# A change to a kernel

A Trainium2 kernel in raw Bass. Each change is traced through the code before it is run; then its result is given, and at the end why.

## The inputs

The reference program's inputs, by name, type and shape:

~~~text
x: float32 [100000, 48]
src: int32 [25000]
dst: int32 [25000]
edge_attr_40: float32 [25000, 40]
edge_weight: float32 [25000]
node_type_119: int32 [100000]
node_vec: float32 [100000]
L1_gnn_W1: float32 [48, 40]
L1_gnn_b1: float32 [48]
L1_gnn_W2: float32 [48, 48]
L1_gnn_b2: float32 [48]
L1_gnn_emb: float32 [119, 32]
L1_gnn_adaptW: float32 [32, 32]
L1_gnn_gamma: float32 [48]
L1_gnn_beta: float32 [48]
L2_gnn_weight: float32 [48, 48]
L2_gnn_bias: float32 [48]
L3_gnn_W: float32 [48, 48]
L3_gnn_b: float32 [48]
~~~

## The kernel

This version passes the check below. Parts that the changes do not touch are left out, as marked.

~~~python
import math
from contextlib import ExitStack, contextmanager
import concourse.bass as bass
from concourse import mybir
P = 128
N, E, D = 100000, 25000, 48
R, TYPES, EMB = 40, 119, 32
BATCH = 14
GROUP = 4
PAIRS = BATCH // 2
TILES = 196
CHUNKS = 56
C = 14
HALF = 7
NODES = P * CHUNKS * C
EDGES = TILES * P
DUMP = GROUP * P
ROWS = NODES + DUMP
TRIPS = 7
BATCHES, GROUPS, BLOCKS = 2, TILES // GROUP // TRIPS, TILES // HALF // TRIPS
BUFFERS = 4
BULK_TRIPS = CHUNKS // BUFFERS
SLOTS = CHUNKS // TRIPS
EPS = 1e-5
W = D + 1
DEG, MULT, TYPE, W0 = D, D + 1, D + 2, D + 4
AGG, TOT, W1 = D + 1, 2 * D + 1, 2 * D + 2
W2 = 2 * D + 1
assert C == BATCH
assert TILES == TRIPS * BATCHES * BATCH == TRIPS * GROUPS * GROUP and EDGES >= E
# ... lines 31 to 38 stand in the diff
NORM2 = [("square2", "ACT", 2), ("var2", "DVE", 2), ("root2", "ACT", 1)]
PARTS = [("rest", "DVE", 2), ("part0", "ACT", 1), ("part1", "ACT", 1)]
EDGE_STAGES = ([("message", "DVE", 2), *PARTS],
               [("load", "SP", 0), ("square", "ACT", 1), ("hot", "DVE", 2), ("turn hot", "PE", 2), ("copy hot", "ACT", 2),
# ... lines 43 to 46 left out
               [("sum", "DVE", 2), *NORM, ("scale", "DVE", 2), *product_stages("weight", "ACT"), *PARTS])
BULK_STAGES = ([],
               [("square", "ACT", 2), ("var", "DVE", 2), ("root", "ACT", 1), ("norm", "DVE", 2), ("store", "ACT", 1)],
               [("rescale", "DVE", 4), *NORM, ("norm", "DVE", 2), *product_stages("gamma", "DVE"), *NORM2,
# ... lines 51 to 56 stand in the diff
def order(streams):
    timed = []
    for start, kind, slot, stages in streams:
        for name, engine, cost in stages:
# ... lines 61 to 67 stand in the diff
def trip_order(layer):
# ... lines 69 to 75 stand in the diff
        streams += [((trip - length[0]) * u, "edge", u, EDGE_STAGES[layer]) for u in range(BATCHES)]
# ... lines 77 to 93 stand in the diff
        PRODUCTS[layer].index((kind, k, "turn " + of))
def slot_of_product(layer, kind, k, of):
    return PRODUCTS[layer].index((kind, k, "turn " + of)) % 2
def graph_layers(nc, x, node_mult, node_type, src_rows, dst_rows, src_tiles, dst_tiles, attr_t, weight_tiles,
                 w1_t, b1, w2_t, b2, emb, emb_t, adapt_t, gamma, beta, weight2, bias2, weight3, bias3, out):
    f32, i32, bf16 = mybir.dt.float32, mybir.dt.int32, mybir.dt.bfloat16
# ... lines 100 to 111 stand in the diff
        def sb(name, shape, dt=f32):
            return ctx.enter_context(nc.sbuf_tensor(name, shape, dt))
        def sem(name):
            return ctx.enter_context(nc.semaphore(name))
        def pair(name):
            return [sem(f"{name}_{u}") for u in range(2)]
        def per_buffer(name):
            return [sem(f"{name}_{u}") for u in range(BUFFERS)]
# ... lines 120 to 123 left out
        dump_row = sb("dump_row", [P, TILES])
        zeros = sb("zeros", [P, W1])
        eps = sb("eps", [P, 1])
        half_pi = sb("half_pi", [P, 1])
# ... lines 128 to 130 left out
        bias2_b = sb("bias2_b", [P, D])
        bias3_b = sb("bias3_b", [P, D])
# ... lines 133 to 140 left out
        emb_parts = sb("emb_parts", [TYPES, 3, EMB], bf16)
        adapted_parts = sb("adapted_parts", [TYPES, 3, EMB], bf16)
# ... lines 143 to 148 left out
        src_f = sb("src_f", [P, TILES])
        dst_f = sb("dst_f", [P, TILES])
        ew = sb("ew", [P, TILES])
        cw = sb("cw", [P, TILES])
        src_seen = sb("src_seen", [P, TILES])
        dst_seen = sb("dst_seen", [P, TILES])
        src_to = sb("src_to", [P, TILES], i32)
        dst_to = sb("dst_to", [P, TILES], i32)
        src_type = sb("src_type", [P, TILES])
# ... lines 158 to 169 left out
        logit = sb("logit", [P, 2, BATCH])
        gate_in = sb("gate_in", [P, 2, BATCH, D])
        emb_in = sb("emb_in", [P, 2, BATCH, EMB])
# ... lines 173 to 179 stand in the diff
        bin_ = sb("bin", [P, BUFFERS, C * W1])
        bout = sb("bout", [P, BUFFERS, C * W0])
        bdev = sb("bdev", [P, BUFFERS, C, D])
# ... lines 183 to 185 left out
        bfac = sb("bfac", [P, BUFFERS, C])
        attr_sb = [bsq[0:R, 2 * u:2 * u + 2, :, :].rearrange("p b c d -> p (b c d)")[:, 0:HALF * P] for u in range(2)]
        hidden = bdev[0:64, 0:2, :, :].rearrange("p b c d -> p (b c d)")[:, 0:HALF * P]
# ... lines 189 to 194 stand in the diff
        ps_turn, ps_prod = [flat[:, 0:1024], flat[:, 3072:4096]], flat[:, 1024:2048]
        ps_hidden = flat[:, 0:1024]
        ps_gate, ps_look = ps[:, 2, :], ps[:, 3, :]
# ... lines 198 to 201 left out
        s_const = sem("const_loaded")
        s_built = sem("const_built")
        s_iota = sem("iota_made")
        s_pool = sem("pool_step")
        s_ready = sem("edge_arrays_ready")
        s_centred = sem("weights_centred")
        s_adapt = sem("adapted_product")
        s_adapted = sem("adapted_ready")
        bulk_in, bulk_in2 = per_buffer("bulk_loaded"), per_buffer("bulk_loaded_sum")
        bulk_used, bulk_out, bulk_stored = per_buffer("bulk_used"), per_buffer("bulk_ready"), per_buffer("bulk_stored")
        attr_in = pair("attr_loaded")
# ... lines 213 to 218 stand in the diff
        s_counted = sem("keys_counted")
        s_same, s_summed, s_staged, s_added = sem("same_ready"), sem("sum_product"), sem("sum_staged"), sem("group_added")
        e_dev, e_sqd, e_var, e_std = pair("edge_state"), pair("edge_squared"), pair("edge_variance"), pair("edge_deviation")
# ... lines 222 to 224 left out
        s_step = sem("vector_step")
        s_hot, s_hott, s_hotc = sem("onehot_ready"), sem("onehot_turned"), sem("onehot_turned_copied")
        s_look, s_looked = sem("types_looked_up"), sem("lookup_taken")
        e_input, b_input = pair("edge_product_input"), per_buffer("bulk_product_input")
        s_turned, s_turnc = sem("input_turned"), sem("input_turned_copied")
        s_prod, s_taken = sem("product_ready"), sem("product_taken")
# ... lines 231 to 234 left out
        def _(sync):
# ... lines 236 to 269 left out
            def begin(k, i, table, first, of, width):
                for j in range(4):
                    n = SLOTS * C // 4
# ... lines 273 to 283 stand in the diff
                    .then_inc(s_zero[k], 16)
# ... lines 285 to 314 stand in the diff
                    for kind, k, stage, engine in ORDERS[layer]:
                        if kind not in kinds or engine != "SP":
# ... lines 317 to 322 stand in the diff
                            sync.dma_start(gate_in[:, k, :, :].rearrange("p t d -> p (t d)"),
                                           gates[:, bass.ds(at * (BATCH * D), BATCH * D)]).then_inc(side_in[k], 16)
                            sync.dma_start(emb_in[:, k, :, :].rearrange("p t d -> p (t d)"),
                                           src_emb[:, bass.ds(at * (BATCH * EMB), BATCH * EMB)]).then_inc(side_in[k], 16)
                        else:
                            u, ii, at = k % BUFFERS, SLOTS // BUFFERS * i + k // BUFFERS, bass.ds((SLOTS * i + k) * C, C)
                            sync.wait_ge(bulk_used[u], BULK_TRIPS * layer + ii + START)
                            if layer == 4:
                                for h, t in ((0, base3_c), (1, agg3_c)):
                                    sync.dma_start(bin_[:, u, h * C * D:(h + 1) * C * D].rearrange("p (c d) -> p c d", d=D),
                                                   t[:, at, :]).then_inc((bulk_in, bulk_in2)[h][u], 16)
                            else:
                                width = (0, W0, W1, W2)[layer]
                                sync.dma_start(bin_[:, u, 0:C * width].rearrange("p (c w) -> p c w", w=width),
                                               (None, table0_c, table1_c, table2_c)[layer][:, at, :]).then_inc(bulk_in[u], 16)
                if layer == 4:
# ... lines 339 to 355 stand in the diff
            def step(ins):
                steps[0] += 1
                ins.then_inc(s_pool, 1)
                pool.wait_ge(s_pool, steps[0])
# ... lines 360 to 363 left out
            pool.memset(zeros[:, :], 0.0).then_inc(s_built, 1)
            pool.wait_ge(s_built, 1)
            pool.dma_start(table0[NODES:ROWS, :].rearrange("(p c) w -> p c w", p=P),
                           zeros[:, 0:W0].rearrange("p (a w) -> p a w", a=1).to_broadcast([P, DUMP // P, W0]))\
                .then_inc(s_added, 16)
# ... lines 369 to 378 left out
            iota = seen_tmp[:, TYPES:TYPES + TILES].bitcast(i32)
            step(pool.iota(iota.rearrange("p (g j) -> p g j", j=GROUP), pattern=[[0, TILES // GROUP], [P, GROUP]],
                           base=NODES, channel_multiplier=1))
# ... lines 382 to 388 stand in the diff
                    pool.wait_ge(rows_used[u], TRIPS * layer + i + START)
                    pool.tensor_copy(row_index[:, u, :], key[:, bass.ds((2 * i + u) * BATCH, BATCH)]).then_inc(index_in[u], 1)
                    pool.wait_ge(index_in[u], TRIPS * layer + i + 1)
                    apart(pool)
                for k in ks:
                    pool.indirect_dma_start(
                        out=rows[:, u, k * width:(k + 1) * width], out_offset=None, in_=table,
                        in_offset=bass.IndirectOffsetOnAxis(ap=row_index[:, u, k:k + 1], axis=0),
                    ).then_inc(rows_in[u], 16)
            def group(layer, i, v):
                to = (table0, table1, table2, agg3)[layer]
                first = (0, AGG, AGG, 0)[layer]
                width = (W, W, D, D)[layer]
                g = GROUPS * TRIPS * layer + GROUPS * i + v
                pool.wait_ge(s_staged, g + 1 + START)
                pool.wait_ge(s_added, 16 * GROUP * g + START_DMA)
                apart(pool)
                for k in range(GROUP):
                    pool.indirect_dma_start(
                        out=to, out_offset=bass.IndirectOffsetOnAxis(ap=to_index[:, v % 2, k:k + 1], axis=0),
# ... lines 409 to 432 stand in the diff
                            continue
                        if kind == "group":
                            group(layer, i - 1, k)
                        elif k == 1:
                            pull(layer, i, 1, (2 * int(stage), 2 * int(stage) + 1))
                        elif not last:
                            pull(layer, i + 1, 0, (2 * int(stage), 2 * int(stage) + 1))
# ... lines 440 to 442 left out
                for v in range(GROUPS):
                    group(layer, TRIPS - 1, v)
        @block.scalar
        def _(act):
# ... lines 447 to 453 stand in the diff
            act.wait_ge(s_const, 16 * 18)
            def group(layer, i, v):
                g = GROUPS * TRIPS * layer + GROUPS * i + v
                width = (W, W, D, D)[layer]
                to = src_to if TO_SRC[layer] else dst_to
                act.wait_ge(s_summed, g + 1 + START)
                act.wait_ge(s_added, 16 * GROUP * (g - 1 if v else g) + START_DMA)
                act.activation(to_index[:, v % 2, :], to[:, bass.ds((GROUPS * i + v) * GROUP, GROUP)], ACT.Copy)
                act.activation(to_add[:, v % 2, 0:GROUP * width], ps_sum[v % 2][:, 0:GROUP * width], ACT.Copy)\
                    .then_inc(s_staged, 1)
            def gate(i, w):
                n = BLOCKS * i + w
                act.wait_ge(s_hpre, n + 1 + START)
                act.wait_ge(s_gpre, n + START)
                act.activation(hidden[0:D, :].rearrange("p (b n) -> p b n", b=2),
                               ps_hidden[0:D, :].rearrange("p (b n) -> p b n", b=2)[:, :, 0:HALF * P // 2],
                               ACT.Silu, bias=b1_sb[:, :]).then_inc(s_hid, 1)
                act.wait_ge(s_gpre, n + 1 + START)
                act.wait_ge(s_gstored, 16 * n + START_DMA)
                act.activation(gate_out, ps_gate[:, 0:HALF * D].rearrange("p (t d) -> p t d", d=D), ACT.Copy).then_inc(s_gate, 1)
                act.wait_ge(s_gate, n + 1 + START)
                act.dma_start(gates[:, bass.ds(n * (HALF * D), HALF * D)], gate_out.rearrange("p t d -> p (t d)"))\
                    .then_inc(s_gstored, 16)
# ... lines 477 to 487 left out
            def hot_copy(n):
                act.wait_ge(s_hott, n + 1 + START)
                act.wait_ge(s_look, n + START)
                act.activation(hot_turned[0:TYPES, :], ps_hot[0:TYPES, 0:BATCH * P], ACT.Copy).then_inc(s_hotc, 1)
# ... lines 492 to 527 left out
            def bulk(layer, i, j, stage):
# ... lines 529 to 542 left out
                elif stage == "store":
                    width = (0, D + 1, D + 1, D, D)[layer]
                    act.wait_ge(bulk_out[u], BULK_TRIPS * layer + ii + 1)
                    act.dma_start((None, table1_c, table2_c, base3_c, out_c)[layer][:, bass.ds((SLOTS * i + j) * C, C), 0:width],
                                  bout[:, u, 0:C * width].rearrange("p (c w) -> p c w", w=width)).then_inc(bulk_stored[u], 16)
# ... lines 548 to 578 stand in the diff
                        continue
                    if kind == "group":
                        group(layer, i - 1, k)
                    elif kind == "edge":
# ... lines 583 to 593 stand in the diff
                act.wait_ge(bulk_stored[u], 16 * BULK_TRIPS * 5 + START_DMA)
        @block.tensor
        def _(pe):
# ... lines 597 to 601 left out
            def gate(i, w):
                n = BLOCKS * i + w
                pe.wait_ge(attr_in[w % 2], 16 * (BLOCKS // 2 * i + w // 2 + 1))
                pe.wait_ge(s_hid, n + START)
                apart(pe)
                for k in range(2):
                    last = pe.matmul(ps_hidden[0:D, k * 512:k * 512 + HALF * P // 2], lhsT=w1_sb[:, :],
                                     rhs=attr_sb[w % 2][:, k * HALF * P // 2:(k + 1) * HALF * P // 2], start=True, stop=True)
                last.then_inc(s_hpre, 1)
                pe.wait_ge(s_hid, n + 1 + START)
                pe.wait_ge(s_gate, n + START)
                for k in range(HALF):
                    last = pe.matmul(ps_gate[:, k * D:(k + 1) * D], lhsT=hidden[0:D + 1, k * P:(k + 1) * P],
                                     rhs=w2_sb[:, :], start=True, stop=True)
                last.then_inc(s_gpre, 1)
            def group(layer, i, v):
# ... lines 618 to 624 left out
                for to in range(GROUP):
                    for of in range(GROUP):
                        for k in range(3):
                            last = pe.matmul(ps_sum[v % 2][:, to * width:(to + 1) * width],
# ... lines 629 to 633 left out
            def turn_hot(n):
                pe.wait_ge(s_hot, n + 1)
                pe.wait_ge(s_hotc, n + START)
                for t in range(BATCH):
                    last = pe.transpose(ps_hot[0:TYPES, t * P:(t + 1) * P], onehot[:, t, :], ident_b[:, :])
                last.then_inc(s_hott, 1)
            def look(n, table):
                pe.wait_ge(s_hotc, n + 1 + START)
                pe.wait_ge(s_looked, n + START)
                for t in range(BATCH):
                    for k in range(3):
                        last = pe.matmul(ps_look[:, t * EMB:(t + 1) * EMB], lhsT=hot_turned[0:TYPES, t * P:(t + 1) * P],
                                         rhs=table[:, k, :], start=(k == 0), stop=(k == 2))
                last.then_inc(s_look, 1)
            def turn(n, slot, of):
                if not isinstance(n, int) or n > 1:
                    pe.wait_ge(s_turnc, n - 1)
                for q in range(PAIRS):
                    last = pe.transpose(ps_turn[slot][0:2 * D, q * P:(q + 1) * P], of[:, q * 2 * D:(q + 1) * 2 * D], ident[:, :])
                last.then_inc(s_turned, 1)
            def product(n, slot, weights, rows_):
                pe.wait_ge(s_turnc, n + 1)
                pe.wait_ge(s_taken, n + START)
                for q in range(PAIRS):
# ... lines 658 to 685 stand in the diff
                        if stage == of:
                            if of == "gamma":
                                product(n, slot, wide_gamma, 2 * D + 1)
                            else:
                                product(n, slot, (wide2, wide3)[layer - 2], 2 * D)
                        elif kind == "edge":
                            pe.wait_ge(e_input[k], EDGE_INPUTS[layer] + (2 * i + (of == "weight") if layer == 2 else i) + 1)
                            turn(n, slot, edev[:, k, :, :].rearrange("p t d -> p (t d)"))
                        else:
# ... lines 695 to 705 stand in the diff
                base, k, i, per = 0, 0, None, 0
                def __call__(self, ins):
                    ins.then_inc(s_step, 1)
                    self.k += 1
                    done = self.base + self.k
                    dve.wait_ge(s_step, done if self.i is None else self.i * self.per + done)
            step = Steps()
            @contextmanager
            def loop(first, end, per):
                with dve.Fori(first, end) as i:
                    step.base, step.k, step.i, step.per = step.base + step.k - first * per, 0, i, per
                    yield i
                    assert step.k == per, step.k
                step.base, step.k, step.i = step.base + end * per, 0, None
# ... lines 720 to 770 left out
            for t, to in ((emb_sb, emb_parts), (adapted, adapted_parts)):
                step(dve.tensor_copy(to[:, 0, :], top_half(t[:, :])))
                step(dve.tensor_tensor(emb_rest[:, :], t[:, :], to[:, 0, :], ALU.subtract))
                step(dve.tensor_copy(to[:, 1, :], top_half(emb_rest[:, :])))
                step(dve.tensor_tensor(to[:, 2, :], emb_rest[:, :], to[:, 1, :], ALU.subtract))
            same_key = (dst_f, src_f, src_f, dst_f)
# ... lines 777 to 788 stand in the diff
                last.then_inc(s_counted, 1)
                dve.wait_ge(s_counted, g + 1 + START)
# ... lines 791 to 801 stand in the diff
                dve.wait_ge(s_hott, n + START)
                dve.tensor_tensor(onehot[:, :, :],
                                  type_iota[:, :].rearrange("p (a n) -> p a n", a=1).to_broadcast([P, BATCH, TYPES]),
                                  types.to_broadcast([P, BATCH, TYPES]), ALU.is_equal).then_inc(s_hot, 1)
# ... lines 806 to 821 left out
            def edge(layer, i, u, stage):
# ... lines 823 to 902 left out
            def bulk(layer, i, j, stage):
# ... lines 904 to 927 left out
                elif stage == "norm":
# ... lines 929 to 939 left out
                    else:
                        inverse(std, b_std[u], n, free)
                        to, signal = (dev, b_input[u]) if layer == 3 else (o, bulk_out[u])
                        dve.tensor_tensor(to, dev, over(std, C), ALU.mult).then_inc(signal, 1)
                elif stage == "take gamma":
                    m = product_number(layer, i, "bulk", j, "gamma")
                    dve.wait_ge(s_prod, m + 1)
                    dve.tensor_tensor(by_pair(sq), pairs(ps_prod), by_pair(row[:, :, 0:D]), ALU.add).then_inc(s_taken, 1)
                    dve.wait_ge(bulk_stored[u], 16 * done + START_DMA)
                    dve.wait_ge(s_taken, m + 1 + START)
                    dve.tensor_copy(o[:, :, D:D + 1], row[:, :, DEG:DEG + 1]).then_inc(b_dev[u], 1)
                elif stage == "norm2":
                    inverse(std, b_std[u], n + 1, free)
                    dve.tensor_tensor(o[:, :, 0:D], sq, over(std, C), ALU.mult).then_inc(bulk_out[u], 1)
                elif stage == "take weight":
                    m = product_number(layer, i, "bulk", j, "weight")
                    dve.wait_ge(bulk_stored[u], 16 * done + START_DMA)
                    dve.wait_ge(s_prod, m + 1)
                    scale = fac.rearrange("p (q k a) -> p q k a", k=2, a=1).to_broadcast([P, PAIRS, 2, D])
# ... lines 959 to 984 stand in the diff
                        continue
                    if kind == "group":
                        group(layer, i - 1, k)
                    elif kind == "edge":
# ... lines 989 to 999 stand in the diff
def kernel(x, src, dst, edge_attr_40, edge_weight, node_type_119, node_vec, L1_gnn_W1, L1_gnn_b1, L1_gnn_W2,
           L1_gnn_b2, L1_gnn_emb, L1_gnn_adaptW, L1_gnn_gamma, L1_gnn_beta, L2_gnn_weight, L2_gnn_bias,
           L3_gnn_W, L3_gnn_b):
# ... lines 1003 to 1020 left out
        "attr_t": t(padded(np.asarray(edge_attr_40), EDGES).T), "weight_tiles": tiles(padded(np.asarray(edge_weight), EDGES)),
# ... lines 1022 to 1033 left out
~~~

## The check

Each version is built for the chip and then run in the instruction-level simulator with its race detector on. The run must end, and the outputs must be finite and agree with the reference within bounds. A version can fail by a data race, a semaphore race, a deadlock, NaN or inf, wrong values, a read of memory that it has not written, or a refusal by the build. The simulator fills memory that was never written with NaN and refuses most reads of bytes that still belong to an earlier tile.

## Change 1, to the kernel above

~~~diff
--- before.py
+++ after.py
@@ -31,8 +31,8 @@
 assert NODES >= N + EDGES - E
 START, START_DMA = 1, 16
 TO_SRC = (0, 1, 1, 0)
-PER_FIRST, PER_GATHER0 = 4, 49
-PER = (0, 20, 42, 22, 0)
+PER_FIRST = 4
+PER = (57, 20, 42, 22, 0)
 def product_stages(of, taker):
     return [("turn " + of, "PE", 2.5), ("copy " + of, "ACT", 2), (of, "PE", 4), ("take " + of, taker, 2)]
 NORM = [("square", "ACT", 2), ("var", "DVE", 2), ("root", "ACT", 1)]
@@ -51,6 +51,7 @@
                 ("norm2", "DVE", 2), ("store", "ACT", 1)],
                [("sum", "DVE", 2), *NORM, ("norm", "DVE", 2), *product_stages("weight", "DVE"), ("store", "ACT", 1)],
                [("sum", "DVE", 2), *NORM, ("norm", "DVE", 2), ("store", "ACT", 1)])
+LOOK_STAGES = [("hot", "DVE", 2), ("turn hot", "PE", 2), ("copy hot", "ACT", 2), ("look", "PE", 6), ("store", "ACT", 0)]
 GROUP_STAGES = [("same", "DVE", 3), ("sums", "PE", 6), ("stage", "ACT", 3), ("add", "Pool", 0)]
 LOAD = 7
 EDGE_NORMS, BULK_NORMS, EDGE_INPUTS, BULK_INPUTS = (0, 0, 7, 21), (0, 0, 14, 42, 56), (0, 0, 0, 14), (0, 0, 0, 14)
@@ -61,7 +62,7 @@
             timed.append((start, len(timed), (kind, slot, name, engine)))
             start += cost
     return [x for _, _, x in sorted(timed)]
-def groups(trip, keys=1):
+def groups(trip):
     gap = (trip - 13) / (GROUPS - 1)
     return [(gap * v, "group", v, GROUP_STAGES) for v in range(GROUPS)] + \
         [(gap * v - LOAD, "group", v, [("keys", "SP", 0)]) for v in range(GROUPS)]
@@ -69,7 +70,14 @@
     trip = TRIP[layer]
     length = [sum(x[2] for x in stages[layer]) for stages in (EDGE_STAGES + ([],), BULK_STAGES)]
     streams = groups(trip) if layer < 4 else []
-    for j in range(SLOTS):
+    if layer == 0:
+        gap = (trip - 5) / GROUPS
+        for v in range(GROUPS):
+            streams += [(gap * v, "count", v, [("count", "DVE", 0)]), (gap * v - LOAD, "count", v, [("keys", "SP", 0)])]
+        streams += [(trip, "aim", 0, [("aim", "DVE", 0)])]
+        streams += [(trip / BLOCKS * w, "gate", w, [("gate", engine, 0) for engine in ("SP", "PE", "ACT")]) for w in range(BLOCKS)]
+        streams += [((trip - length[0]) * u + 4, "look", u, LOOK_STAGES) for u in range(BATCHES)]
+    for j in range(SLOTS if layer else 0):
         start = (trip - length[1]) / (SLOTS - 1) * j
         streams += [(start, "bulk", j, BULK_STAGES[layer]), (start - LOAD, "bulk", j, [("load", "SP", 0)])]
     if layer < 4:
@@ -77,17 +85,13 @@
         streams += [(start * trip, "pull", u, [(str(k), "Pool", 0.38 * trip / PAIRS) for k in range(PAIRS)])
                     for start, u in ((0, 1), (0.55, 0))]
     return order(streams)
-TRIP = (50, 55, 92, 75, 50)
-GATHER0 = order([(25 * u, "edge", u, EDGE_STAGES[0]) for u in range(BATCHES)]
-                + [(7 * v, "count", v, [("keys", "SP", 1), ("count", "DVE", 0)]) for v in range(GROUPS)]
-                + [(12 * w, "gate", w, [("gate", "all", 0)]) for w in range(BLOCKS)])
-SCATTER0 = order(groups(TRIP[0]) + [(25 * u, "look", u, [("hot", "DVE", 2), ("turn hot", "PE", 2), ("copy hot", "ACT", 2),
-                                                         ("look", "PE", 6), ("store", "ACT", 0)]) for u in range(BATCHES)])
-ORDERS = (None, *(trip_order(layer) for layer in (1, 2, 3, 4)))
-PRODUCTS = [[x[:3] for x in o or () if x[2] in ("turn gamma", "turn weight")] for o in ORDERS]
+TRIP = (60, 55, 92, 75, 50)
+ORDERS = [trip_order(layer) for layer in range(5)]
+FRESH, LATE = ("edge", "bulk", "count", "aim", "gate", "look"), ("group",)
+PRODUCTS = [[x[:3] for x in o if x[2] in ("turn gamma", "turn weight")] for o in ORDERS]
 for made, o in zip(PRODUCTS, ORDERS):
     for step_ in ("copy ", "", "take "):
-        assert [x[:3] for x in o or () if x[2] in (step_ + "gamma", step_ + "weight")] == \
+        assert [x[:3] for x in o if x[2] in (step_ + "gamma", step_ + "weight")] == \
             [(kind, k, x.replace("turn ", step_)) for kind, k, x in made]
 def product_number(layer, i, kind, k, of):
     return sum(TRIPS * len(PRODUCTS[a]) for a in range(layer)) + len(PRODUCTS[layer]) * i + \
@@ -100,12 +104,13 @@
     ALU, ACT, AX = mybir.AluOpType, mybir.ActivationFunctionType, mybir.AxisListType
     def dram(name, shape):
         return nc.dram_tensor(name, shape, f32, kind="Internal").ap()
+    rows0 = dram("rows0", [NODES, W0])
     table0, table1, table2 = dram("table0", [ROWS, W0]), dram("table1", [ROWS, W1]), dram("table2", [ROWS, W2])
     base3, agg3 = dram("base3", [NODES, D]), dram("agg3", [ROWS, D])
     gates, src_emb = dram("gates", [P, TILES * D]), dram("src_emb", [P, TILES * EMB])
     def by_chunk(t):
         return t[0:NODES, :].rearrange("(p c) w -> p c w", p=P)
-    x_c, table0_c, table1_c, table2_c = by_chunk(x), by_chunk(table0), by_chunk(table1), by_chunk(table2)
+    x_c, rows0_c, table0_c, table1_c, table2_c = by_chunk(x), by_chunk(rows0), by_chunk(table0), by_chunk(table1), by_chunk(table2)
     base3_c, agg3_c, out_c = by_chunk(base3), by_chunk(agg3), by_chunk(out)
     ctx = ExitStack()
     with ctx:
@@ -173,7 +178,7 @@
         onehot = sb("onehot", [P, BATCH, TYPES], bf16)
         hot_turned = sb("hot_turned", [P, BATCH * P], bf16)
         turned = sb("turned", [P, 2, PAIRS * P])
-        keyrow = sb("keyrow", [P, 2, 2, DUMP], i32)
+        keyrow = sb("keyrow", [P, 2, DUMP], i32)
         same = sb("same", [P, 2, GROUP, DUMP], bf16)
         to_add = sb("to_add", [P, 2, GROUP * W])
         to_index = sb("to_index", [P, 2, GROUP], i32)
@@ -189,6 +194,8 @@
         gate_out = bdev[:, 2, 0:HALF, :]
         looked = bdev[:, 3, :, 0:EMB]
         mult_in, type_in = rows[:, 0, 0:CHUNKS * C], rows[:, 1, 0:CHUNKS * C].bitcast(i32)
+        count_keys = bin_[:, :, :].rearrange("p b n -> p (b n)")[:, 0:4 * DUMP].bitcast(i32)\
+            .rearrange("p (s k n) -> p s k n", s=2, k=2)
         seen_tmp = edev[:, 0, :, :].rearrange("p b d -> p (b d)")
         ps = ctx.enter_context(nc.psum_tensor("ps", [P, 8, 512], f32))
         flat = ps[:, :, :].rearrange("p b n -> p (b n)")
@@ -213,6 +220,8 @@
         s_hpre, s_hid = sem("hidden_product"), sem("hidden_ready")
         s_gpre, s_gate, s_gstored = sem("gate_product"), sem("gate_ready"), sem("gate_stored")
         s_estored = sem("src_emb_stored")
+        s_copied = sem("table0_copied")
+        count_in = pair("count_keys_loaded")
         s_zero = [sem(f"sums_started_{k}") for k in range(4)]
         key_in, rows_in, rows_used, index_in = pair("keyrow_loaded"), pair("rows_gathered"), pair("rows_used"), pair("index_staged")
         side_in, side_used = pair("gate_and_emb_loaded"), pair("gate_and_emb_used")
@@ -273,11 +282,6 @@
                     sync.dma_start(by_chunk(table)[:, bass.ds((4 * i + j) * n, n), first:first + width],
                                    of[:, 0:width].rearrange("p (a w) -> p a w", a=1).to_broadcast([P, n, width]))\
                         .then_inc(s_zero[k], 16)
-            def keyrows(g, v, which):
-                for k in which:
-                    sync.dma_start(keyrow[:, v % 2, k, :],
-                                   (dst_rows, src_rows)[k][:, bass.ds(g * DUMP, DUMP)].to_broadcast([P, DUMP]))\
-                        .then_inc(key_in[v % 2], 16)
             def begin_dump(k, table, width):
                 sync.dma_start(table[NODES:ROWS, :].rearrange("(p c) w -> p c w", p=P),
                                zeros[:, 0:width].rearrange("p (a w) -> p a w", a=1).to_broadcast([P, DUMP // P, width]))\
@@ -285,30 +289,22 @@
             def group_keys(layer, i, v):
                 g = GROUPS * i + v
                 sync.wait_ge(s_same, (GROUPS * TRIPS * layer + (g - 1 if v else g)) + START)
-                keyrows(g, v, (TO_SRC[layer],))
-            with sync.Fori(0, TRIPS) as i:
-                for kind, k, stage, _ in GATHER0:
-                    if stage == "keys":
-                        g = GROUPS * i + k
-                        sync.wait_ge(s_counted, (g - 1 if k else g) + START)
-                        keyrows(g, k, (0, 1))
-                    elif kind == "gate":
-                        j = BLOCKS * i + k
-                        sync.wait_ge(s_hpre, (j - 1 if k else j) + START)
-                        sync.dma_start(attr_sb[k % 2], attr_t[:, bass.ds(j * (HALF * P), HALF * P)]).then_inc(attr_in[k % 2], 16)
-                begin(1, i, table1, AGG, zeros, D + 1)
-            begin_dump(1, table1, W1)
+                sync.dma_start(keyrow[:, v % 2, :],
+                               (dst_rows, src_rows)[TO_SRC[layer]][:, bass.ds(g * DUMP, DUMP)].to_broadcast([P, DUMP]))\
+                    .then_inc(key_in[v % 2], 16)
+            for u in range(BUFFERS):
+                sync.wait_ge(bulk_stored[u], 16 * BULK_TRIPS + START_DMA)
+            for k in range(TRIPS):
+                n = NODES // TRIPS
+                sync.dma_start(table0[k * n:k * n + n, :], rows0[k * n:k * n + n, :]).then_inc(s_copied, 16)
             sync.wait_ge(s_centred, 1)
-            sync.wait_ge(s_counted, GROUPS * TRIPS + START)
-            with sync.Fori(0, TRIPS) as i:
-                for _, v, stage, _ in SCATTER0:
-                    if stage == "keys":
-                        group_keys(0, i, v)
-            for layer in (1, 2, 3, 4):
-                sync.wait_ge(s_added, 16 * TILES * layer + START_DMA)
-                for u in range(BUFFERS):
-                    sync.wait_ge(bulk_stored[u], 16 * BULK_TRIPS * layer + START_DMA)
+            for layer in range(5):
+                if layer:
+                    sync.wait_ge(s_added, 16 * TILES * layer + START_DMA)
+                    for u in range(BUFFERS):
+                        sync.wait_ge(bulk_stored[u], 16 * BULK_TRIPS * layer + START_DMA)
                 if layer == 1:
+                    sync.wait_ge(s_counted, GROUPS * TRIPS + START)
                     sync.wait_ge(s_gstored, 16 * TILES // HALF + START_DMA)
                     sync.wait_ge(s_estored, 16 * TILES // BATCH + START_DMA)
                 def trip(i, kinds):
@@ -317,6 +313,17 @@
                             continue
                         if kind == "group":
                             group_keys(layer, i - 1, k)
+                        elif kind == "count":
+                            g = GROUPS * i + k
+                            sync.wait_ge(s_counted, (g - 1 if k else g) + START)
+                            for h in range(2):
+                                sync.dma_start(count_keys[:, k % 2, h, :],
+                                               (dst_rows, src_rows)[h][:, bass.ds(g * DUMP, DUMP)].to_broadcast([P, DUMP]))\
+                                    .then_inc(count_in[k % 2], 16)
+                        elif kind == "gate":
+                            j = BLOCKS * i + k
+                            sync.wait_ge(s_hpre, (j - 1 if k else j) + START)
+                            sync.dma_start(attr_sb[k % 2], attr_t[:, bass.ds(j * (HALF * P), HALF * P)]).then_inc(attr_in[k % 2], 16)
                         elif kind == "edge":
                             sync.wait_ge(side_used[k], i + START)
                             at = 2 * i + k
@@ -339,17 +346,17 @@
                     with sync.Fori(0, TRIPS) as i:
                         trip(i, ("bulk",))
                     continue
-                trip(0, ("edge", "bulk"))
-                started = (None, (table2, AGG, bias2_b, D), (agg3, 0, bias3_b, D), None)[layer]
+                trip(0, FRESH)
+                started = ((table1, AGG, zeros, D + 1), (table2, AGG, bias2_b, D), (agg3, 0, bias3_b, D), None)[layer]
                 if started:
                     begin(layer + 1, 0, *started)
                 with sync.Fori(1, TRIPS) as i:
-                    trip(i, ("edge", "bulk", "group"))
+                    trip(i, FRESH + LATE)
                     if started:
                         begin(layer + 1, i, *started)
                 if started:
-                    begin_dump(layer + 1, started[0], (None, W2, D)[layer])
-                trip(TRIPS, ("group",))
+                    begin_dump(layer + 1, started[0], (W1, W2, D)[layer])
+                trip(TRIPS, LATE)
         @block.gpsimd
         def _(pool):
             steps = [0]
@@ -382,7 +389,7 @@
             pool.tensor_copy(dump_row[:, :], iota).then_inc(s_iota, 1)
             pool.wait_ge(s_const, 16 * 18)
             def pull(layer, i, u, ks):
-                table = (table0, table0, table1, table2)[layer]
+                table = (rows0, table0, table1, table2)[layer]
                 width = (W0, W0, W1, W2)[layer]
                 if 0 in ks:
                     key = dst_i if TO_SRC[layer] else src_i
@@ -409,24 +416,18 @@
                         in_=to_add[:, v % 2, k * width:(k + 1) * width], in_offset=None,
                         element_offset=first, compute_op=ALU.add,
                     ).then_inc(s_added, 16)
-            for u in range(BUFFERS):
-                pool.wait_ge(bulk_stored[u], 16 * BULK_TRIPS + START_DMA)
-            with pool.Fori(0, TRIPS) as i:
-                for u in range(2):
-                    pull(0, i, u, range(BATCH))
-            for u in range(2):
-                pool.wait_ge(rows_in[u], 16 * BATCH * TRIPS)
-            with pool.Fori(0, TRIPS) as i:
-                for v in range(GROUPS):
-                    group(0, i, v)
-            for layer in (1, 2, 3):
-                pool.wait_ge(s_added, 16 * TILES * layer + START_DMA)
+            for layer in range(4):
+                if layer:
+                    pool.wait_ge(s_added, 16 * TILES * layer + START_DMA)
                 for u in range(BUFFERS):
-                    pool.wait_ge(bulk_stored[u], 16 * BULK_TRIPS * layer + START_DMA)
+                    pool.wait_ge(bulk_stored[u], 16 * BULK_TRIPS * max(layer, 1) + START_DMA)
                 pull(layer, 0, 0, range(BATCH))
                 pull(layer, 0, 1, range(BATCH))
                 pull(layer, 1, 0, range(BATCH))
-                pool.wait_ge(s_zero[layer], 16 * (4 * TRIPS + 1))
+                if layer:
+                    pool.wait_ge(s_zero[layer], 16 * (4 * TRIPS + 1))
+                else:
+                    pool.wait_ge(s_copied, 16 * TRIPS)
                 def trip(i, last=False):
                     for kind, k, stage, engine in ORDERS[layer]:
                         if engine != "Pool":
@@ -447,7 +448,7 @@
             with act.Fori(0, BULK_TRIPS) as i:
                 for u in range(BUFFERS):
                     act.wait_ge(bulk_out[u], i + 1)
-                    act.dma_start(table0_c[:, bass.ds((BUFFERS * i + u) * C, C), :],
+                    act.dma_start(rows0_c[:, bass.ds((BUFFERS * i + u) * C, C), :],
                                   bout[:, u, :].rearrange("p (c w) -> p c w", w=W0)).then_inc(bulk_stored[u], 16)
             act.wait_ge(s_adapt, 1)
             act.activation(adapted[:, :], ps_gate[0:TYPES, 0:EMB], ACT.Copy).then_inc(s_adapted, 1)
@@ -548,31 +549,18 @@
             act.wait_ge(s_built, 1)
             act.dma_start(gates[:, 0:D], zeros[:, 0:D]).then_inc(s_gstored, 16)
             act.dma_start(src_emb[:, 0:EMB], zeros[:, 0:EMB]).then_inc(s_estored, 16)
-            with act.Fori(0, TRIPS) as i:
-                for kind, k, stage, engine in GATHER0:
-                    if kind == "edge" and engine == "ACT":
-                        edge(0, i, k, stage)
-                    elif kind == "gate":
-                        gate(i, k)
-            act.wait_ge(s_ready, 1)
-            act.activation(cw[:, :], cw[:, :], ACT.Sin, bias=half_pi[:, :], scale=-math.pi / 12).then_inc(s_ready, 1)
-            act.wait_ge(s_ready, 2)
-            act.activation(cw[:, :], cw[:, :], ACT.Square).then_inc(s_ready, 1)
-            with act.Fori(0, TRIPS) as i:
-                for kind, k, stage, engine in SCATTER0:
-                    if stage == "stage":
-                        group(0, i, k)
-                    elif stage == "copy hot":
-                        hot_copy(2 * i + k)
-                    elif stage == "store":
-                        n = 2 * i + k
-                        act.wait_ge(s_look, n + 1 + START)
-                        act.wait_ge(s_estored, 16 * n + START_DMA)
-                        act.activation(looked, ps_look[:, 0:BATCH * EMB].rearrange("p (t d) -> p t d", d=EMB),
-                                       ACT.Copy).then_inc(s_looked, 1)
-                        act.wait_ge(s_looked, n + 1 + START)
-                        act.dma_start(src_emb[:, bass.ds(n * (BATCH * EMB), BATCH * EMB)].rearrange("p (t d) -> p t d", d=EMB),
-                                      looked).then_inc(s_estored, 16)
+            def look(i, u, stage):
+                n = 2 * i + u
+                if stage == "copy hot":
+                    hot_copy(n)
+                else:
+                    act.wait_ge(s_look, n + 1 + START)
+                    act.wait_ge(s_estored, 16 * n + START_DMA)
+                    act.activation(looked, ps_look[:, 0:BATCH * EMB].rearrange("p (t d) -> p t d", d=EMB), ACT.Copy)\
+                        .then_inc(s_looked, 1)
+                    act.wait_ge(s_looked, n + 1 + START)
+                    act.dma_start(src_emb[:, bass.ds(n * (BATCH * EMB), BATCH * EMB)].rearrange("p (t d) -> p t d", d=EMB),
+                                  looked).then_inc(s_estored, 16)
             def trip(layer, i, kinds):
                 for kind, k, stage, engine in ORDERS[layer]:
                     if kind not in kinds or engine != "ACT":
@@ -583,11 +571,20 @@
                         edge(layer, i, k, stage)
                     elif kind == "bulk":
                         bulk(layer, i, k, stage)
-            for layer in (1, 2, 3):
-                trip(layer, 0, ("edge", "bulk"))
+                    elif kind == "gate":
+                        gate(i, k)
+                    else:
+                        look(i, k, stage)
+            for layer in range(4):
+                trip(layer, 0, FRESH)
                 with act.Fori(1, TRIPS) as i:
-                    trip(layer, i, ("edge", "bulk", "group"))
-                trip(layer, TRIPS, ("group",))
+                    trip(layer, i, FRESH + LATE)
+                trip(layer, TRIPS, LATE)
+                if layer == 0:
+                    act.wait_ge(s_ready, 1)
+                    act.activation(cw[:, :], cw[:, :], ACT.Sin, bias=half_pi[:, :], scale=-math.pi / 12).then_inc(s_ready, 1)
+                    act.wait_ge(s_ready, 2)
+                    act.activation(cw[:, :], cw[:, :], ACT.Square).then_inc(s_ready, 1)
             with act.Fori(0, TRIPS) as i:
                 trip(4, i, ("bulk",))
             for u in range(BUFFERS):
@@ -658,28 +655,18 @@
                     last = pe.matmul(ps_prod[:, q * P:q * P + 2 * D], lhsT=turned[0:rows_, slot, q * P:(q + 1) * P],
                                      rhs=weights[:, :], start=True, stop=True)
                 last.then_inc(s_prod, 1)
-            with pe.Fori(0, TRIPS) as i:
-                for kind, k, _, _ in GATHER0:
-                    if kind == "gate":
-                        gate(i, k)
-            with pe.Fori(0, TRIPS) as i:
-                for kind, k, stage, _ in SCATTER0:
-                    if stage == "sums":
-                        group(0, i, k)
-                    elif stage == "turn hot":
-                        turn_hot(2 * i + k)
-                    elif stage == "look":
-                        look(2 * i + k, emb_parts)
             def trip(layer, i, kinds):
                 for kind, k, stage, engine in ORDERS[layer]:
                     if kind not in kinds or engine != "PE":
                         continue
                     if kind == "group":
                         group(layer, i - 1, k)
+                    elif kind == "gate":
+                        gate(i, k)
                     elif stage == "turn hot":
-                        turn_hot(TILES // BATCH + 2 * i + k)
+                        turn_hot(TILES // BATCH * layer + 2 * i + k)
                     elif stage == "look":
-                        look(TILES // BATCH + 2 * i + k, adapted_parts)
+                        look(TILES // BATCH * layer + 2 * i + k, (emb_parts, adapted_parts)[layer])
                     else:
                         of = stage.split()[-1]
                         n, slot = product_number(layer, i, kind, k, of), slot_of_product(layer, kind, k, of)
@@ -695,11 +682,11 @@
                             u = k % BUFFERS
                             pe.wait_ge(b_input[u], BULK_INPUTS[layer] + SLOTS // BUFFERS * i + k // BUFFERS + 1)
                             turn(n, slot, bdev[:, u, :, :].rearrange("p c d -> p (c d)"))
-            for layer in (1, 2, 3):
-                trip(layer, 0, ("edge", "bulk"))
+            for layer in range(4):
+                trip(layer, 0, FRESH)
                 with pe.Fori(1, TRIPS) as i:
-                    trip(layer, i, ("edge", "bulk", "group"))
-                trip(layer, TRIPS, ("group",))
+                    trip(layer, i, FRESH + LATE)
+                trip(layer, TRIPS, LATE)
         @block.vector
         def _(dve):
             class Steps:
@@ -777,12 +764,12 @@
             def count(i, v):
                 g = GROUPS * i + v
                 per = 4 if v % 2 == 0 else 3
-                dve.wait_ge(key_in[v % 2], i * (per * 32) + (v // 2 + 1) * 32)
+                dve.wait_ge(count_in[v % 2], i * (per * 32) + (v // 2 + 1) * 32)
                 for k, (key, seen) in enumerate(((dst_f, dst_seen), (src_f, src_seen))):
                     for j in range(GROUP):
                         at = bass.ds(g * GROUP + j, 1)
                         last = dve.scalar_tensor_tensor(
-                            seen_tmp[:, 0:(j + 1) * P], keyrow[:, v % 2, k, 0:(j + 1) * P], key[:, at],
+                            seen_tmp[:, 0:(j + 1) * P], count_keys[:, v % 2, k, 0:(j + 1) * P], key[:, at],
                             earlier[:, DUMP - j * P:DUMP + P], ALU.is_equal, ALU.mult, accum_out=seen[:, at])
                         if k == 0 or j < GROUP - 1:
                             step(last)
@@ -791,11 +778,11 @@
             def group(layer, i, v):
                 g = GROUPS * TRIPS * layer + GROUPS * i + v
                 per = 4 if v % 2 == 0 else 3
-                before = TRIPS * per * (32 + 16 * layer)
+                before = TRIPS * per * 16 * layer
                 dve.wait_ge(key_in[v % 2], before + i * (per * 16) + (v // 2 + 1) * 16)
                 dve.wait_ge(s_summed, (g - 1 if v else g) + START)
                 for j in range(GROUP):
-                    last = dve.tensor_scalar(same[:, v % 2, j, :], keyrow[:, v % 2, TO_SRC[layer], :],
+                    last = dve.tensor_scalar(same[:, v % 2, j, :], keyrow[:, v % 2, :],
                                              same_key[layer][:, bass.ds((GROUPS * i + v) * GROUP + j, 1)], None, ALU.is_equal)
                 last.then_inc(s_same, 1)
             def hot(n, types):
@@ -959,26 +946,14 @@
                     dve.tensor_tensor(by_pair(o), pairs(ps_prod), scale, ALU.mult).then_inc(s_taken, 1)
                     dve.wait_ge(s_taken, m + 1 + START)
                     dve.tensor_tensor(o, o, dev, ALU.add).then_inc(bulk_out[u], 1)
-            with loop(0, TRIPS, PER_GATHER0) as i:
-                for kind, k, stage, engine in GATHER0:
-                    if stage == "count":
-                        count(i, k)
-                    elif kind == "edge" and engine == "DVE":
-                        edge(0, i, k, stage)
-            for key, seen, to in ((dst_f, dst_seen, dst_to), (src_f, src_seen, src_to)):
-                tmp = seen_tmp[:, 0:TILES]
-                step(dve.tensor_scalar(seen[:, :], seen[:, :], 1.0, None, ALU.min))
-                step(dve.tensor_tensor(tmp, dump_row[:, :], key[:, :], ALU.subtract))
-                step(dve.tensor_tensor(tmp, tmp, seen[:, :], ALU.mult))
-                step(dve.tensor_tensor(to[:, :], key[:, :], tmp, ALU.add))
-            with loop(0, TRIPS, 0) as i:
-                for _, k, stage, _ in SCATTER0:
-                    if stage == "same":
-                        group(0, i, k)
-                    elif stage == "hot":
-                        hot(2 * i + k, src_type[:, bass.ds((2 * i + k) * BATCH, BATCH)].rearrange("p (t a) -> p t a", a=1))
-            dve.wait_ge(s_gate, TILES // HALF + START)
-            dve.wait_ge(s_ready, 3)
+            def aim(i):
+                at = bass.ds(i * (GROUPS * GROUP), GROUPS * GROUP)
+                for key, seen, to in ((dst_f, dst_seen, dst_to), (src_f, src_seen, src_to)):
+                    tmp = seen_tmp[:, 0:GROUPS * GROUP]
+                    step(dve.tensor_scalar(seen[:, at], seen[:, at], 1.0, None, ALU.min))
+                    step(dve.tensor_tensor(tmp, dump_row[:, at], key[:, at], ALU.subtract))
+                    step(dve.tensor_tensor(tmp, tmp, seen[:, at], ALU.mult))
+                    step(dve.tensor_tensor(to[:, at], key[:, at], tmp, ALU.add))
             def trip(layer, i, kinds):
                 for kind, k, stage, engine in ORDERS[layer]:
                     if kind not in kinds or engine != "DVE":
@@ -989,11 +964,21 @@
                         edge(layer, i, k, stage)
                     elif kind == "bulk":
                         bulk(layer, i, k, stage)
-            for layer in (1, 2, 3):
-                trip(layer, 0, ("edge", "bulk"))
+                    elif kind == "count":
+                        count(i, k)
+                    elif kind == "aim":
+                        aim(i)
+                    else:
+                        dve.wait_ge(rows_used[k], i + 1 + START)
+                        hot(2 * i + k, src_type[:, bass.ds((2 * i + k) * BATCH, BATCH)].rearrange("p (t a) -> p t a", a=1))
+            for layer in range(4):
+                if layer == 1:
+                    dve.wait_ge(s_gate, TILES // HALF + START)
+                    dve.wait_ge(s_ready, 3)
+                trip(layer, 0, FRESH)
                 with loop(1, TRIPS, PER[layer]) as i:
-                    trip(layer, i, ("edge", "bulk", "group"))
-                trip(layer, TRIPS, ("group",))
+                    trip(layer, i, FRESH + LATE)
+                trip(layer, TRIPS, LATE)
             with loop(0, TRIPS, PER[4]) as i:
                 trip(4, i, ("bulk",))
 _PADDED = EDGES - E
~~~

### Trace

1. Diff inventory, in order.
 - Constants: `PER` gains 57 for layer 0; `PER_GATHER0`, `GATHER0`, `SCATTER0` go; `LOOK_STAGES`, `FRESH`, `LATE` come; `TRIP[0]` is 60.
 - `trip_order(0)`: streams count, aim, gate, look, edge, group, pull.
 - DRAM `rows0`; `keyrow` shrinks to `[P, 2, DUMP]`; `count_keys` is a view of `bin_`; semaphores `s_copied`, `count_in`.
 - SP: copies `rows0` to `table0`, then runs layer 0 as a trip layer.
 - Pool: layer 0 pulls from `rows0`; adds wait on `s_copied`.
 - ACT: the first bulk pass stores to `rows0`; `look`; gate inside trips; cosine work moves after layer 0.
 - PE: gate, hot and look inside trips.
 - DVE: `count_in`, `aim(i)`, a `rows_used` wait before `hot`.

2. Step counting. `GROUPS` = 196/4/7 = 7. One `count` steps 4 times for k=0 and 3 for k=1; the last instruction increments `s_counted`. That is 7*7 = 49, the old constant. `aim` adds 2*4 = 8, giving 57. Old layer 0 edges added none, since 49 was asserted. Trip 0 outside the loop makes 57 steps; `loop(1, 7, 57)` sets base to 57 - 57 = 0 and waits `i*57 + k`, so i=1 starts from 57. `trip(TRIPS, LATE)` holds only groups, which make no steps. The count agrees.

3. Are the bytes of `count_keys` free? `bin_` has 4*14*98 = 5488 words; the view takes 2048, in buffers 0 and 1. SP first waits `bulk_stored[u]` at 16*14+16 on all four buffers, so the first pass has finished with them. The next writer is the layer 1 load, after `sync.wait_ge(s_counted, GROUPS * TRIPS + START)`, 49+1. Each slot holds two 512-word int32 rows, the dtype `keyrow` had. Closed by those two waits.

4. Count key counters. Each load pair adds 32 to `count_in[k % 2]`. Slot 0 has v=0,2,4,6 (per 4), slot 1 has three. Trip 0, v=2 waits 64; trip 3, v=0 waits 3*128+32 = 416; trip 6, v=6 waits 768+128 = 896, the total 7*4*32. Reuse: v=2 waits `s_counted` >= g-1+1, so group g-2 is done; v=0 waits for all earlier ones. For group keys, `before = TRIPS * per * 16 * layer` matches one DMA per group now that counting has its own semaphore.

5. Does `table0` have its contents before adds, and do pulls see additions? The ACT pass stores to `rows0`; SP waits for every store and issues seven copies of 100352/7 = 14336 rows each. Pool waits `s_copied` at 16*7 = 112, the full total, before any group. The Trainium skill's DMA page says only the full increment means that data landed; this is the full one. Layer 0 pulls read `rows0`, which nothing adds to, after Pool's `bulk_stored` wait. Dump rows of `table0` are zeroed by Pool under `s_added`'s first 16. SP's layer 1 reads wait for all of `s_added`, which follows Pool's copy wait.

6. Does ACT read `dst_to` before `aim` writes it? In trip i, ACT handles `group(0, i-1, v)`, which waits `s_summed`; that follows PE, which follows `s_same` from DVE. DVE issues aim(i-1) at time 60, the end of trip i-1, and each of its writes is waited by `step`. Groups of i-1 come in trip i. For the last trip, aim(6) precedes `trip(TRIPS, LATE)`. The last count before aim is waited through `s_counted`. Closed.

7. `hot` now runs inside the gather. Source types for tiles of (i, u) come from the gathered rows. The added `dve.wait_ge(rows_used[k], i + 1 + START)` asks for that edge's row use to finish; message is at 0 and 54, hot at 4 and 58. The left-out edge code must attach that increment no earlier than the last read of the rows, `src_type` extraction included; the name and the Pool's reuse wait agree with this. The line itself is not printed.

8. Deadlock by in-order queues? PE's `gate` blocks on `s_hid` until ACT reaches its gate. Gates sit at 0, 15, 30, 45. An ACT item earlier than a gate depends on PE items at earlier times still: stage at gap*v+9 needs sums at gap*v+3; copy hot at 8 needs turn at 6; store at 16 needs look at 10. SP/PE/ACT gate ties sort SP, PE, ACT. SP key loads are seven units ahead but wait only on work two groups back, or on the previous trip for v=0. Pool pull u=1 ends near 23, before the edge at 54; pull u=0 for the next trip runs 33 to 56, after the edge at 0. Trip 0 is served by the prefetches. No cycle.

9. Shared SBUF views with gate, look and sums now concurrent: `hidden` uses `bdev` buffers 0 and 1, `gate_out` 2, `looked` 3; `attr_sb` uses `bsq`. Layer 0 has no bulk slots (`SLOTS if layer else 0`). Layer 1 bulk waits on SP loads behind `s_gstored` and `s_estored`; DVE also waits `s_gate` at 29. `seen_tmp` in `edev` is written by count and aim on one stepped queue. Disjoint.

10. PSUM. `ps_hidden` is banks 0-1, `ps_gate` 2, `ps_look` 3. `ps_turn` takes 0-1 and 6-7 and `ps_prod` 2-3, and layers 2 and 3 run these beside sums, which leaves banks 4-5 to `ps_sum`. `ps_hot` needs 14*128 bf16 = 3584 bytes, two banks; its definition is left out. Gate and hot formerly ran in separate phases, so banks 0-1 would newly collide and 6-7 would not. This stays the open point.

11. Indices and dispatch. `turn_hot(14*layer + 2i + k)` gives 0..13 then 14..27; the table tuple is indexed only by layers 0 and 1. The dispatch `else` branches on ACT and DVE receive only look, and the one on SP only bulk. `s_zero[1]` totals 16*(28+1), as waited. The cosine on ACT follows layer 0 and DVE waits `s_ready` 3 before layer 1. Three new semaphores replace nothing critical; the removed `rows_in` drain before adds is unneeded, since gathers read `rows0`.

12. Weighing. No certain fault appears in the printed lines. The riskiest new access is the add into `table0` while gathers still run, closed by `rows0` and `pool.wait_ge(s_copied, 16 * TRIPS)`. Residual risk is the unseen bank of `ps_hot` and the unseen `rows_used` increment. The forecast is a pass, with a race as the alternative.

Verdict before the run: it passes the check (chance of passing: 71 in 100).

### Result

The version passed the check.

## Why change 1 passed

A near version deadlocked:

~~~text
DeadlockException: Deadlock detected!
simulate(): machine quiescent with 5 timeline(s) still parked — deadlock:
  Core 0: DVE waits for an instruction of its own.
  The program has branches, so an instruction said to be still to come may never run.
  Core 0: DVE is stuck at I-13032 (EventSemaphore, just before kernel.py:790): rows_used_1 (Sem148) is 1 and must be >= 2. DVE I-13071 (TensorCopy, kernel.py:834) would add 1, but comes 21 instructions after this wait, on the same engine; 7 more instructions would add to it.
[cut]
~~~

From that version to this one:

~~~diff
--- before.py
+++ after.py
@@ -77,5 +77,5 @@
         streams += [(trip, "aim", 0, [("aim", "DVE", 0)])]
         streams += [(trip / BLOCKS * w, "gate", w, [("gate", engine, 0) for engine in ("SP", "PE", "ACT")]) for w in range(BLOCKS)]
-        streams += [(trip / 2 * u + 4, "look", u, LOOK_STAGES) for u in range(BATCHES)]
+        streams += [((trip - length[0]) * u + 4, "look", u, LOOK_STAGES) for u in range(BATCHES)]
     for j in range(SLOTS if layer else 0):
         start = (trip - length[1]) / (SLOTS - 1) * j
~~~

The change could most easily have broken in the order of DVE's own queue. Layer 0 now runs hot beside the gather, and hot first waits `dve.wait_ge(rows_used[k], i + 1 + START)` for an increment that DVE itself makes later or earlier in the same list.

An edge starts at `(trip - length[0]) * u`. `EDGE_STAGES[0]` costs 2 + 2 + 1 + 1 = 6, so with `TRIP[0]` 60 edge 1 has message at 54 and rest at 56. The passing line `((trip - length[0]) * u + 4, "look", u, LOOK_STAGES)` puts its hot at 58, behind both DVE stages. For u = 0 the order is 0, 2, then hot at 4.

The near version wrote `trip / 2 * u + 4`, so hot of u = 1 stood at 34, ahead of the edge at 54. The message shows this: in trip 0 the wait needs 0 + 1 + 1 = 2, `rows_used_1` is 1, and the TensorCopy I-13071 that would add 1 comes 21 instructions later on the same engine.

The rule comes from the code and the message: a wait must not stand ahead, in one engine's stream, of the only increment that can meet it.

On a chip. No chip run of this version is shown, and a pass in the simulator leaves that open.

The trace in hindsight. The forecast was right. Step 7 met the real risk: it sets message at 0 and 54 before hot at 4 and 58, though it omits rest at 2 and 56. Step 8 claims "No cycle" and does not repeat that order on DVE's queue; the conclusion holds. Step 7 still rested on the left-out edge code for the increment; it is settled by the pass, and the near run names a DVE TensorCopy. Step 12 named the add into `table0` as riskiest.

Step 2 is false in "sets base to 57 - 57 = 0": `step.base + step.k - first * per` keeps the setup steps, and the printed table splitting alone makes 2 * 4 = 8. The 57 per trip is right.

Step 10 left the bank of `ps_hot` open; the run met no PSUM conflict there in the simulator.

To carry over. When a generated schedule places a wait on an engine that also makes the awaited increment, compute both start times and check that the increment's stage is issued first for every slot, including u = 1.
